# A change to a kernel

A Trainium2 kernel in raw Bass. Each change is traced through the code before it is run; then its result is given, and at the end why.

## The inputs

From the reference program:

~~~python
kernel_name = 'mk_adaln_d1_jaxref_r4_47b42b'
~~~

The reference program's inputs, by name, type and shape:

~~~text
L0_attn_input_: float32 [4, 512, 512]
L0_attn_in_proj_w: float32 [3136, 512]
L0_attn_conv1d_weight: float32 [2048, 1, 4]
L0_attn_conv1d_bias: float32 [2048]
L0_attn_z_bias: float32 [1024]
L0_attn_D: float32 [64]
L0_attn_out_proj_w: float32 [512, 1024]
L0_ffn_weight: float32 [512, 512]
L0_ffn_bias: float32 [512]
L0_c: float32 [4, 512]
L0_wmod: float32 [512, 3072]
~~~

## The kernel

This version passes the check below. Parts that the changes do not touch are left out, as marked.

~~~python
from contextlib import ExitStack
import concourse.bass as bass
from concourse import mybir
F32 = mybir.dt.float32
# ... lines 5 to 10 stand in the diff
HD = DI // NH
HG = NH // NG
KC = D // P
Q = 64
NC = L // Q
GP = NG // 2
U_TOK = 2 * Q
UPS = L // U_TOK
STEPS = GP * NB
NU = STEPS * UPS
NT = 6
KS = 4
# ... lines 23 to 27 left out
R_NEG, R_POS, R_ALL = 64, 80, 84
# ... lines 29 to 40 left out
def wait(eng, sem, count):
    if not isinstance(count, int) or count > 0:
        eng.wait_ge(sem, count)
class Shared:
    pass
def overlaid(nc, ctx, name, shape):
    with nc.sbuf_tensor(name, shape, F32R) as early:
        pass
    late = ctx.enter_context(nc.sbuf_tensor(name + "_place", shape, F32))
    return early, late
def adaln_kernel(nc, x, w_in, conv_w, conv_b, z_bias, d_skip, w_out, w_ffn, b_ffn, cond, w_mod, out):
    with ExitStack() as ctx:
        s = Shared()
        def sb(name, shape, dt=F32):
            return ctx.enter_context(nc.sbuf_tensor(name, shape, dt))
# ... lines 56 to 58 left out
        s.A, s.DB, s.XT, s.GB = (s.bank[4], s.bank[5], s.bank[0]), s.bank[1], s.bank[2], s.bank[3]
        s.ident = sb("ident", [P, P])
        s.mod_t = sb("mod_t", [P, 4, KC, NB])
        s.h_hi = sb("h_hi", [P, NB, KC, L], F32R)
        s.h_lo, h_place = overlaid(nc, ctx, "h_lo", [P, NB, KC, L])
# ... lines 64 to 77 left out
        s.ga, s.bias, s.alpha = late[:, 0:4, :, :].rearrange("p b k n -> p b (k n)"), *(
            late[:, 4 + i, :, :].rearrange("p k n -> p (k n)") for i in range(2))
# ... lines 80 to 83 left out
        s.wend = sb("wend", [P, GP, NB, UPS, 2 * HG])
# ... lines 85 to 89 left out
        with nc.Block() as block:
            @block.sync
            def _(sp):
# ... lines 93 to 95 left out
            def _(pe):
# ... lines 97 to 99 left out
            def _(act):
# ... lines 101 to 103 left out
            def _(dve):
# ... lines 105 to 107 left out
            def _(pool):
# ... lines 109 to 111 left out
    def sb(name, shape, dt=F32):
        return ctx.enter_context(nc.sbuf_tensor("t_" + name, shape, dt))
    def sem(name):
        return ctx.enter_context(nc.semaphore("t_" + name))
# ... lines 116 to 134 left out
def first_part(nc, s, outer, x, w_in, conv_w, conv_b, z_bias, d_skip, cond, w_mod):
    def sem(name):
        return outer.enter_context(nc.semaphore("p_" + name))
# ... lines 138 to 143 stand in the diff
    gs, ga = kept("gs", [P, 2, NB, KC]), kept("ga", [P, 2, NB, KC])
    with ExitStack() as ctx:
        def sb(name, shape, dt=F32):
            return ctx.enter_context(nc.sbuf_tensor("p_" + name, shape, dt))
        c4, th4, row = sb("c4", [NB, D]), sb("th4", [NB, D]), sb("row", [P, 2, D])
        wa_raw, xn2, _ = sb("wa_raw", [NH, D]), sb("xn2", [P, 2, D]), sb("pad5", [P, 4, D])
        wraw, wst = sb("wraw", [P, 2, D]), sb("wst", [P, 2, 2 * P])
        stage, hf = sb("stage", [R_ALL, 2 * HG * Q]), sb("hf", [P, 2, L])
        wm = sb("wm", [P, KC, 2 * D])
        xt, xn = sb("xt", [P, 4, D]), sb("xn", [P, 2, D])
        lstage, _ = sb("lstage", [R_ALL, 2 * U_TOK]), sb("pad2", [P, P])
        wa_hi, wa_lo, _ = sb("wa_hi", [P, KC, 3 * NH], F32R), sb("wa_lo", [P, KC, 3 * NH], F32R), sb("pad3", [P, 2, P])
        hf2 = sb("hf2", [P, 2, L])
# ... lines 157 to 163 stand in the diff
    zero_sc = sem("zero_sc")
    gate_abs, gate_v, gate_pe, gate_ready = sem("gate_abs"), sem("gate_v"), sem("gate_pe"), sem("gate_ready")
    ln_bn, ln_st, ln_eps, ln_rs, ln_n = sem("ln_bn"), sem("ln_st"), sem("ln_eps"), sem("ln_rs"), sem("ln_n")
    t_pe, h_act = sem("t_pe"), sem("h_act")
    h_lo = [sem("h_lo_pool"), sem("h_lo_dve")]
    wa_pe, wa_act, wa_dve, gpc_half = sem("wa_pe"), sem("wa_act"), sem("wa_dve"), sem("gpc_half")
    wt_pe, w_act, w_pool = sem("wt_pe"), sem("w_act"), sem("w_pool")
    a_pe, we_pe, we_ev = sem("a_pe"), sem("we_pe"), sem("we_ev")
    a_exp, a_act, a_v = ([sem(f"{n}{i}") for i in range(2)] for n in ("a_exp", "a_act", "a_v"))
    N_SMALL = 10 + 2
    A_DT, A_SUM, A_END, A_LO = 13, 14, 15, 16
    B_HI, B_EA, B_CD, B_WE = 1, 2, 3, 4
# ... lines 176 to 183 stand in the diff
    LOW_ON_DVE = (5, 7)
    ROOTS = ((0, 4), (4, 6), (6, 8), (8, 12), (12, 16))
    MOD, DTB = s.bank[6], s.bank[7]
# ... lines 187 to 192 left out
    def lows(n):
        own = sum(m in LOW_ON_DVE for m in range(n + 1))
        return n + 1 - own, own
    def wait_low(eng, n):
        on_pool, on_dve = lows(n)
        wait(eng, h_lo[0], on_pool)
        wait(eng, h_lo[1], on_dve)
# ... lines 200 to 206 left out
    MODA = MOD[:, P:3 * P]
# ... lines 208 to 215 left out
    def sync(sp):
# ... lines 217 to 227 left out
        def load_weights(t):
            if t >= 2:
                sp.wait_ge(wt_pe, 2 * (t - 2) + 2)
            first = tile_rows(0, W_TILE[t])
# ... lines 232 to 270 left out
    def store_decays(sp, pb):
        rows2 = slice(pb * P, pb * P + P)
        hi, sums, ea = (s.chain[:, pb, i, :] for i in (2, 3, 4))
# ... lines 274 to 290 left out
    def gpsimd(pool):
# ... lines 292 to 298 left out
        def constant_shapes():
# ... lines 300 to 318 left out
            pool.affine_select(out=even, in_=even, compare_op=ALU.is_ge, fill=0.0,
                               base=17, pattern=[[0, 2], [0, Q]], channel_multiplier=-1).then_inc(konst, 1)
            pool.wait_ge(konst, 8)
            pool.affine_select(out=odd, in_=odd, compare_op=ALU.is_ge, fill=0.0,
                               base=-18, pattern=[[0, 2], [0, Q]], channel_multiplier=1).then_inc(konst, 1)
        def chunk_starts():
            cmv = chunk_on[:, :].rearrange("p (c q) -> p c q", q=Q)
            pool.wait_ge(konst, 9)
            pool.affine_select(out=cmv, in_=cmv, compare_op=ALU.not_equal, fill=0.0,
                               base=0, pattern=[[0, NC], [1, Q]], channel_multiplier=0).then_inc(konst, 1)
        def low_part(n):
            b, k = n // KC, n % KC
            pool.wait_ge(h_act, n + 1)
            pool.tensor_tensor(s.h_lo[:, b, k, :], hf_of(n), s.h_hi[:, b, k, :].bitcast(F32),
                               ALU.subtract).then_inc(h_lo[0], 1)
        def roots(n):
            a, b = ROOTS[n]
            pool.wait_ge(ln_st, b)
            pool.tensor_scalar(rstd[:, a:b, 0:1], mv[:, a:b, 1:2], EPS, None, ALU.add).then_inc(ln_eps, 1)
# ... lines 338 to 340 left out
        def weights(n):
            t, w = W_TILE[n // 2], slice(2 * (n % 2), 2 * (n % 2) + 2)
            pool.wait_ge(w_act, n + 1)
            pool.tensor_tensor(s.w_lo[:, t, w, :], wst[:, n % 2, :].rearrange("p (k r) -> p k r", k=2),
                               s.w_hi[:, t, w, :].bitcast(F32), ALU.subtract).then_inc(w_pool, 1)
        constant_shapes()
        pool.wait_ge(konst, 9)
# ... lines 348 to 361 left out
        for n in range(8, 12):
            weights(n)
# ... lines 364 to 371 stand in the diff
        dve.wait_ge(ln_bn, i + 1)
        dve.bn_aggr(mv[:, i, :], st[:, i, :]).then_inc(ln_st, 1)
    def vector(dve, convolve, silu):
# ... lines 375 to 382 left out
        dve.scalar_tensor_tensor(out=c4[:, :], in0=th4[:, :], scalar=1.0, in1=c4[:, :],
                                 op0=ALU.add, op1=ALU.mult).then_inc(cond_step, 1)
        dve.wait_ge(cond_step, 3)
        dve.wait_ge(zero_sc, 1)
        dve.tensor_scalar(scT[:, :, 0:NB], MOD[:, 0:KC * NB].rearrange("p (k b) -> p k b", k=KC),
                          0.5, None, ALU.mult).then_inc(cond_step, 1)
        def modulation(n):
            dve.wait_ge(mod_pe, 1)
            dve.tensor_scalar(s.mod_t[:, n, :, :].rearrange("p (j i) b -> p j i b", j=2), early_columns((CA, SA)[n]),
                              1.0 - n % 2, None, ALU.add).then_inc(mod_ready, 1)
        def normalize(i):
            dve.wait_ge(ln_rs, rooted(i))
            if i >= 4:
                dve.wait_ge(t_pe, i - 3)
            dve.tensor_scalar(xn_of(i), x_of(i), mv[:, i, 0:1], rstd[:, i, 1:2],
                              ALU.subtract, ALU.mult).then_inc(ln_n, 1)
        def low_part(n):
            b, k = n // KC, n % KC
            dve.wait_ge(h_act, n + 1)
            dve.tensor_tensor(s.h_lo[:, b, k, :], hf_of(n), s.h_hi[:, b, k, :].bitcast(F32),
                              ALU.subtract).then_inc(h_lo[1], 1)
        for i in range(4):
# ... lines 405 to 410 stand in the diff
                          wa_hi[:, :, 64:128].bitcast(F32), ALU.subtract).then_inc(wa_dve, 1)
        for i in range(4, 7):
# ... lines 413 to 431 left out
        dve.tensor_scalar(s.gpc[:, :, :], s.gpc[:, :, :], 0.5, None, ALU.mult).then_inc(gpc_half, 1)
# ... lines 433 to 498 left out
    def decays(act, pb):
        end, hi, pl, ea = (s.chain[:, pb, i, :] for i in (1, 2, 3, 4))
# ... lines 501 to 517 left out
    def scalar(act, linear, tanh):
        act.wait_ge(d_c, 16)
        act.activation(th4[:, :], c4[:, :], ACT.Tanh, scale=0.5).then_inc(cond_step, 1)
        def make_h(n):
# ... lines 522 to 524 left out
            scale, bias = s.mod_t[:, 0, k, b:b + 1], s.mod_t[:, 1, k, b:b + 1]
# ... lines 526 to 593 left out
    def turn_rows(pe, late):
        pe.wait_ge(sec_cp, 1 + late)
        dst = MOD if late else MODA
# ... lines 597 to 599 left out
    def dt_inputs(pe, pb, q):
# ... lines 601 to 603 left out
        first = 64 - 64 * q
# ... lines 605 to 731 left out
def tile_order():
# ... lines 733 to 738 left out
    for p, (n, t) in enumerate(places):
        if n >= STEPS:
            continue
        for part in range(2):
            half = 2 * p + part
# ... lines 744 to 748 left out
TILES, PART_AT, TILE_END = tile_order()
TILE_NO = {nt: k for k, nt in enumerate(TILES)}
# ... lines 751 to 773 left out
def main_part(nc, s, outer, start, x, w_in, w_out, w_ffn, b_ffn):
    with ExitStack() as ctx:
        def sb(name, shape, dt=F32):
            return ctx.enter_context(nc.sbuf_tensor("m_" + name, shape, dt))
        def sem(name):
            return outer.enter_context(nc.semaphore("m_" + name))
        m_ = Shared()
        xs, Bt = sb("xs", [P, 2, 2, L]), sb("Bt", [P, 2, L])
        Ct, cv = sb("Ct", [P, 2, L]), sb("cv", [P, 3, L])
# ... lines 783 to 796 stand in the diff
        dd_ready = sem("dd_ready")
        in_done, lin_done, tap_done, conv_done, tanh_done, silu_done = (
# ... lines 799 to 807 stand in the diff
        NP = NWP + NWO + NWF
        m_.in_done, m_.silu_done, m_.exp_done, m_.m_done, m_.yd_done, m_.xt_done, m_.t1_done = (
            in_done, silu_done, exp_done, m_done, yd_done, xt_done, t1_done)
        m_.g_done, m_.yo_done, m_.y_out, m_.y_stored, m_.w_lo_done, m_.w_copied, m_.d_done = (
            g_done, yo_done, y_out, y_stored, w_lo_done, w_copied, d_done)
        def tok(u):
            return slice((u % UPS) * U_TOK, (u % UPS + 1) * U_TOK)
        def chunk(u, c):
            first = (u % UPS) * U_TOK + c * Q
            return slice(first, first + Q)
# ... lines 818 to 821 left out
        def rows_of(i):
            r = (i - NWP) // 2 % 4
            return slice(r * P, (r + 1) * P)
        def high_of(i):
            half = slice(2 * (i % 2), 2 * (i % 2) + 2)
            if i < NWP:
                return s.w_hi[:, W_ORDER[i % 12 // 2], half, :]
            return s.h_hi[:, (i - NWP) // 8, half, rows_of(i)]
        def low_of(i):
            half = slice(2 * (i % 2), 2 * (i % 2) + 2)
            if i < NWP:
                return s.w_lo[:, W_ORDER[i % 12 // 2], half, :]
# ... lines 834 to 839 stand in the diff
            ea_v = s.ea_d.rearrange("(b g q h) t -> b g q h t", b=NB, g=GP, q=2)
            dd_v = s.dd_d.rearrange("(b g q h) t -> b g q h t", b=NB, g=GP, q=2)
# ... lines 842 to 846 left out
            def load_decays(u):
                gp, b = u // (NB * UPS), u // UPS % NB
                for c in range(2):
                    first = R_POS + 2 * c
                    sp.dma_start(s.R[first:first + 2, u % 2, :, :].bitcast(F32).rearrange("r q (h s) -> r (q h) s", s=Q),
                                 a_v[:, b, gp, :, chunk(u, c)]).then_inc(rl_ready[u % 2], 16)
                for r in range(2):
                    first = R_NEG + HG * r
                    sp.dma_start(s.Lm[first:first + HG, u % 2, :, :].bitcast(F32),
                                 na_v[r, b, gp, :, :, tok(u)]).then_inc(rl_ready[u % 2], 16)
            def load_scales(n):
                for q in range(2):
                    for_heads = ea_v[n % NB, n // NB, q].unsqueeze(1).broadcast_to([HG, HD, L])
                    sp.dma_start(ea[:, n % 2, q, :], for_heads).then_inc(ea_ready[n % 2], 16)
            def load_skips(n):
                wait(sp, t1_done, 2 * n)
# ... lines 863 to 865 left out
            def load_weights(gp, i):
                t = W_ORDER[i]
                src = w_x[gp, t] if t < 2 else w_bc[t - 2, gp] if t < 4 else w_z[gp, t - 4]
# ... lines 869 to 872 left out
                sp.dma_start(wraw[:, i % 2, :], src).then_inc(wraw_ready[i % 2], 16)
            def load_last_weights(j):
                r, hh = j % 4, j // 4
                if j == 0:
                    sp.wait_ge(start.we_ev, 2 * UPS)
                if hh < 2:
                    src = w_out[r * P:(r + 1) * P, hh * D:(hh + 1) * D]
                else:
                    src = w_ffn[r * P:(r + 1) * P, :]
# ... lines 882 to 899 left out
            for v in range(-2, NU):
# ... lines 901 to 936 left out
                if v == 61:
# ... lines 938 to 941 left out
                    sp.dma_start(s.bias, b_ffn.rearrange("(o n) -> o n", o=1).broadcast_to([P, D])).then_inc(s.d_bias, 16)
            sp.wait_ge(d_done, 2 * NU)
# ... lines 944 to 947 left out
        def store_last(sp):
            y_v = s.y_d.rearrange("(g q p) t -> g p q t", q=2, p=P)
            sp.wait_ge(y_out, 2 * STEPS)
            sp.dma_start(y_v[GP - 1][:, :, (NB - 1) * L:NB * L], t1[:, :, :]).then_inc(y_stored, 16)
        def tensor(pe, tail):
            def project(k, part):
                n, t = TILES[k]
                if part == 0:
                    if n % NB == 0 and n >= NB:
                        pe.wait_ge(w_lo_done, (n // NB - 1) * 12 + 2 * W_ORDER.index(t) + 2)
                    if n < NB:
                        pe.wait_ge(start.w_pool, start.weights_ready(t))
# ... lines 960 to 963 left out
                    wait(pe, silu_done, k - 2)
                for m in range(6 * part, 6 * part + 6):
                    kc, w, h = m // 3, (s.w_hi, s.w_hi, s.w_lo)[m % 3], (s.h_hi, s.h_lo, s.h_hi)[m % 3]
# ... lines 967 to 969 left out
            def decay(u, q):
                if q == 0:
                    pe.wait_ge(rl_ready[u % 2], 64 * (u // 2 + 1))
                wait(pe, exp_done, 2 * u + q)
                pe.matmul(DB[:, :], s.Lm[:, u % 2, q, :], s.R[:, u % 2, q, :], start=True, stop=True).then_inc(d_done, 1)
            def turn_x(u):
                n = u // UPS
                if u % UPS == 0:
                    pe.wait_ge(silu_done, TILE_NO[n, 1] + 1)
                wait(pe, xp_done, u)
                for q in range(2):
                    ins = pe.transpose(XT[:, q * P:(q + 1) * P], xs[:, n % 2, q, tok(u)], s.ident[:, :])
                ins.then_inc(xt_done, 1)
            def turn_b(u):
                n = u // UPS
# ... lines 985 to 1002 stand in the diff
                pe.wait_ge(xw_done, u + 1)
                pe.wait_ge(bt_read, u + 1)
# ... lines 1005 to 1036 stand in the diff
                if half == 0:
                    if i < NWP:
                        pe.wait_ge(wraw_ready[raw % 2], 16 * (raw // 2 + 1))
# ... lines 1040 to 1043 left out
                wait(pe, w_copied, i)
                for k in range(2):
                    ins = pe.transpose(XT[:, k * P:(k + 1) * P], src[:, (2 * half + k) * P:(2 * half + k + 1) * P], s.ident[:, :])
                ins.then_inc(w_pe, 1)
            def alpha():
                pe.wait_ge(ones_ready, 1)
# ... lines 1050 to 1055 stand in the diff
                u = v + 2
                for sl in range(4):
                    slot = 4 * v + sl
                    if (v, sl) == (-2, 2):
                        start.turn_sections(pe)
                    if (v, sl) == (-1, 0):
# ... lines 1062 to 1074 stand in the diff
                        decay(u, 1)
                        turn_b(u)
                    if slot + 8 in PART_AT:
                        project(*PART_AT[slot + 8])
                    if sl == 1 and u < NU:
                        if slot >= 1 and piece_at(slot - 1) is not None:
                            pe.wait_ge(w_copied, piece_at(slot - 1) + 1)
                        if v in (-2, 5):
                            pe.wait_ge(start.we_ev, UPS if v < 0 else 2 * UPS)
# ... lines 1084 to 1093 stand in the diff
                    if (v, sl) == (NU - 1, 1):
                        alpha()
        def scalar(act, tail):
            def linear(k):
# ... lines 1098 to 1100 left out
                wait(act, silu_done, k - 2)
                scale, bias = (s.gpc[:, gp, o + KS - 1:o + KS], s.gpc[:, gp, o + KS:o + KS + 1]) if t < 4 else (0.5, s.gpc[:, gp, 16 + t:17 + t])
                act.activation(cv[:, k % 3, :], A[k % 3][:, :], ACT.Identity, scale=scale, bias=bias).then_inc(lin_done, 1)
# ... lines 1104 to 1109 left out
            def exponent(u, q):
                act.wait_ge(d_done, 2 * u + q + 1)
                wait(act, yd_done, u - 1)
                act.activation(M[:, u % 2, q, :], DB[:, :], ACT.Exp).then_inc(exp_done, 1)
            def spread(u):
# ... lines 1115 to 1126 stand in the diff
                act.wait_ge(w_pe, i + 1)
                if i >= NWP + NWO:
                    act.wait_ge(in_done, TILE_NO[LAST - 1, 4] + 1)
                    act.activation(s.sign[:, 2 * half:2 * half + 2, rows_of(i)], turned, ACT.Copy, scale=2.0, bias=-1.0).then_inc(w_copied, 1)
                    return
                wait(act, w_lo_done, i - 1)
                if i < 2:
                    act.wait_ge(start.w_pool, 2 * NT)
                act.activation(high_of(i), turned, ACT.Copy)
                act.activation(wst[:, half, :], XT[:, 0:256], ACT.Copy).then_inc(w_copied, 1)
            def magnitudes(r):
                act.wait_ge(s.raw_ready[NWO // 2 + r], 16)
# ... lines 1139 to 1145 stand in the diff
                    slot = 4 * v + sl
                    if (v, sl) == (-2, 2):
                        start.gate_sizes(act)
                    if (v, sl) == (-1, 0):
                        start.gate_rows(act)
                    if slot >= 1 and piece_at(slot - 1) is not None:
                        weights(piece_at(slot - 1))
                    if (v, sl) == (2, 1):
# ... lines 1154 to 1159 stand in the diff
                        exponent(u, 0)
                        spread(u)
                    if sl == 3 and u < NU:
# ... lines 1163 to 1166 left out
                    if sl == 3 and v in SIGN_AT:
                        magnitudes(SIGN_AT[v])
                    if (v, sl) in ((60, 0), (61, 0)):
# ... lines 1170 to 1172 left out
            act.activation(s.alpha, XT[:, :], ACT.Copy).then_inc(s.al_done, 1)
        def vector(dve, tail):
            def convolve(k):
# ... lines 1176 to 1178 left out
                for tap in range(KS - 2, -1, -1):
# ... lines 1180 to 1182 left out
                    ins = dve.scalar_tensor_tensor(out=cv[:, k % 3, lag:], in0=A[k % 3][:, 0:L - lag],
                                                   scalar=s.gpc[:, gp, o:o + 1], in1=cv[:, k % 3, lag:],
                                                   op0=ALU.mult, op1=ALU.add)
                    ins.then_inc(conv_done if tap == 0 else tap_done, 1)
            def silu(k):
                n, t = TILES[k]
                dve.wait_ge(tanh_done, k + 1)
                if t < 2 and n >= 2:
                    dve.wait_ge(xt_done, UPS * (n - 1))
                    dve.wait_ge(t1_done, 2 * n - 2)
                if t == 2 and n >= 2:
                    dve.wait_ge(g_done, UPS * (n - 1))
                if t == 3 and n >= 2:
                    dve.wait_ge(yo_done, UPS * (n - 1))
                if t >= 4:
                    wait(dve, y_out, 2 * n)
                    dve.wait_ge(start.a_pe, 2)
                dst = (xs[:, n % 2, 0, :], xs[:, n % 2, 1, :], Bt[:, n % 2, :], Ct[:, n % 2, :], gate[:, 0, :], gate[:, 1, :])[t]
                dve.scalar_tensor_tensor(out=dst, in0=A[k % 3][:, :], scalar=1.0, in1=cv[:, k % 3, :],
                                         op0=ALU.add, op1=ALU.mult).then_inc(silu_done, 1)
            def mix(u, q):
# ... lines 1204 to 1235 stand in the diff
                dve.wait_ge(s_part, n * (NC - 2) + w)
                dve.tensor_tensor(S[:, m % 4, :], S1[:, c, :], added, ALU.add).then_inc(s_new, 1)
            def signs(r):
# ... lines 1239 to 1241 left out
                dve.tensor_scalar(s.wdiag[:, r, :], s.ident[:, :], s.wsum[:, r:r + 1], 1.0 / D, ALU.mult, ALU.mult).then_inc(s.w_diag, 1)
            start.vector(dve, convolve, silu)
            for v in range(-2, NU):
                for sl in range(4):
                    slot = 4 * v + sl
                    if (v, sl) == (-2, 2):
                        start.mlp_columns(dve)
                    if (v, sl) == (-2, 3):
                        start.gate_values(dve)
                    if (v, sl) == (-1, 1):
                        start.skips(dve, 0)
                    if sl == 1 and 0 <= v + 1 < NU:
# ... lines 1254 to 1264 left out
                    if (v, sl) == (-1, 3):
                        start.softplus(dve, 1)
                    if (v, sl) == (0, 3):
                        start.finish_times(dve, 1)
                    if (v, sl) == (1, 3):
                        start.sums(dve, 1)
                    if (v, sl) == (2, 3):
                        start.low_sums(dve, 1)
                    if (v, sl) == (4, 3):
                        start.skips(dve, 1)
                    if sl == 3 and v - 1 in SIGN_AT:
                        signs(SIGN_AT[v - 1])
                    if (v, sl) == (NU - 1, 0):
# ... lines 1278 to 1285 stand in the diff
        def gpsimd(pool, tail):
            def weigh(u):
                n, i = u // UPS, u % UPS
                pool.wait_ge(xp_done, u + 1)
                wait(pool, st_done, u)
# ... lines 1291 to 1299 stand in the diff
                if w == 0 or w == NC - 1:
                    return
                pool.wait_ge(cd_ready[b // 2], 32)
                pool.wait_ge(s_new, n * (NC - 1) + w)
                pool.tensor_tensor(S1[:, c, :].rearrange("p (h d) -> p h d", h=HG),
                                   S[:, (m - 1) % 4, :].rearrange("p (h d) -> p h d", h=HG),
                                   cd[:, b // 2, gp, :, b % 2 * NC + w].unsqueeze(2).broadcast_to([P, HG, HD]), ALU.mult).then_inc(s_part, 1)
            def skip(n, q):
                if q == 0:
                    pool.wait_ge(silu_done, TILE_NO[n, 1] + 1)
                    pool.wait_ge(dd_ready, 32 * (n + 1))
                    wait(pool, y_stored, 16 * n)
# ... lines 1312 to 1321 stand in the diff
                pool.wait_ge(t2_done, 2 * n + q + 1)
                pool.tensor_tensor(t1[:, q, :], t1[:, q, :], gate[:, q, :], ALU.mult).then_inc(y_out, 1)
# ... lines 1324 to 1330 left out
            start.gpsimd(pool)
            for v in range(-2, NU):
# ... lines 1333 to 1338 stand in the diff
                for sl in range(2):
                    slot = 4 * v + sl
                    if slot >= 1 and piece_at(slot - 1) is not None:
                        split(piece_at(slot - 1))
                if v >= 4 and m == 0:
                    gate_out(done, 0)
                if v + 2 < NU:
                    weigh(v + 2)
                    fade(v + 2, 0)
                if v >= 4 and m == 0:
                    gate_out(done, 1)
                if v > 0 and i == (2 if n == 0 else 1):
# ... lines 1351 to 1357 stand in the diff
                    tail.low_y(pool, Step(0, v - 60))
        m_.store_last, m_.close = store_last, close
        m_.sync, m_.tensor, m_.scalar, m_.vector, m_.gpsimd = sync, tensor, scalar, vector, gpsimd
        return m_
def load_tail_y(nc, s, sp, b, t):
    y_v = s.y_d.rearrange("(k p) (b t n) -> b t p k n", p=P, b=NB, t=L // P)
    sp.dma_start(s.yt[t].rearrange("p a (k n) -> p (a k) n", n=P), y_v[b, t]).then_inc(s.d_y[t], 16)
def load_gate(s, sp, g, b):
    sp.dma_start((s.ga, s.gb)[g][:, b, :], s.g_d[g, b:b + 1, :].broadcast_to([P, D])).then_inc((s.d_ga, s.d_gb)[g][b], 16)
# ... lines 1367 to 1369 left out
def tail_part(nc, s, ctx, main, x, out):
    def sb(name, shape, dt=F32):
        return ctx.enter_context(nc.sbuf_tensor("t_" + name, shape, dt))
    def sem(name):
        return ctx.enter_context(nc.semaphore("t_" + name))
    KI, TT = DI // P, L // P
    hf, h_hi = sb("hf", [P, 2, KC, P]), sb("h_hi", [P, 2, KC, P], F32R)
    h_lo = sb("h_lo", [P, 2, KC, P], F32R)
    f1, o, small = sb("f1", [P, 2, D]), sb("o", [P, 2, D]), sb("small", [P, D])
    xn, _ = sb("xn", [P, 2, D]), sb("rest", [P, D])
    st_, mv, rstd = (small[:, a:a + 2 * n].rearrange("p (i n) -> p i n", i=2) for a, n in ((0, 6), (12, 2), (16, 3)))
    half, down = small[:, 22:23], small[:, 23:25]
# ... lines 1382 to 1386 left out
    konst, gb_read, scaled = sem("konst"), sem("gb_read"), sem("scaled")
    yhi_done, ylo_done, op_done = sem("yhi_done"), sem("ylo_done"), sem("op_done")
    gated, x2_done, bn_done, st_done, eps_done, pw_done, rs_done, xn_done = (
        sem(n) for n in ("gated", "x2_done", "bn_done", "st_done", "eps_done", "pw_done", "rs_done", "xn_done"))
    tr_done, hf_done, hhi_done, hlo_done, ffn_done, f1_done, res_done, o_done = (
        sem(n) for n in ("tr_done", "hf_done", "hhi_done", "hlo_done", "ffn_done", "f1_done", "res_done", "o_done"))
# ... lines 1393 to 1397 left out
    FIRST, LAST = Step(0, 0), Step(NB - 1, TT - 1)
# ... lines 1399 to 1435 left out
    def scalar(act):
        def normalize(st):
# ... lines 1438 to 1441 left out
            act.activation(rstd[:, st.b % 2, 2:3], down[:, st.b % 2:st.b % 2 + 1], ACT.Copy,
                           scale=rstd[:, st.b % 2, 1:2]).then_inc(rs_done, 1)
            act.wait_ge(rs_done, st.n(1, 1))
            act.activation(xn[:, st.b % 2, :], x2[:, st.b, :], ACT.Identity, scale=rstd[:, st.b % 2, 1:2],
                           bias=rstd[:, st.b % 2, 2:3]).then_inc(xn_done, 1)
        def modulated(st, k, dst):
            return act.activation(dst[:, st.b % 2, k, :], TB[st.b % 2][:, k * P:(k + 1) * P], ACT.Identity,
                                  scale=s.mod_t[:, 2, k, st.gp].unsqueeze(1), bias=s.mod_t[:, 3, k, st.gp].unsqueeze(1))
# ... lines 1450 to 1583 left out
    def total(eng, st):
# ... lines 1585 to 1663 left out
~~~

## The check

Each version is built for the chip and then run in the instruction-level simulator with its race detector on. The run must end, and the outputs must be finite and agree with the reference within bounds. A version can fail by a data race, a semaphore race, a deadlock, NaN or inf, wrong values, a read of memory that it has not written, or a refusal by the build. The simulator fills memory that was never written with NaN and refuses most reads of bytes that still belong to an earlier tile.

## Change 1, to the kernel above

~~~diff
--- before.py
+++ after.py
@@ -5,6 +5,7 @@
 F32R = mybir.dt.float32r
 ALU = mybir.AluOpType
 ACT = mybir.ActivationFunctionType
+AX = mybir.AxisListType
 P = 128
 NB, L, D = 4, 512, 512
 DI, NG, NS, NH = 1024, 8, 64, 64
@@ -138,6 +139,7 @@
     def kept(name, shape):
         return outer.enter_context(nc.sbuf_tensor("p_" + name, shape, F32))
     chunk_on = kept("chunk_on", [P, L])
+    s.own_half = kept("own_half", [P, 2])
     scT, st, mv, rstd = kept("scT", [P, KC, 32]), kept("st", [P, 16, 6]), kept("mv", [P, 16, 2]), kept("rstd", [P, 16, 2])
     half, dcol, cde = kept("half", [P, 1]), kept("dcol", [P, 1]), kept("cde", [P, 2, NC])
     grow = kept("grow", [2 * NB * KC, P])
@@ -157,7 +159,7 @@
     d_c, d_wa, d_small, d_gate = sem("d_c"), sem("d_wa"), sem("d_small"), sem("d_gate")
     d_scr, d_dd = [sem(f"d_scr{i}") for i in range(2)], [sem(f"d_dd{i}") for i in range(2)]
     d_x, d_wm, d_w = [sem(f"d_x{i}") for i in range(4)], [sem(f"d_wm{i}") for i in range(2)], [sem(f"d_w{i}") for i in range(2)]
-    konst, kcopy, zeroed = sem("konst"), sem("kcopy"), sem("zeroed")
+    konst, kcopy = sem("konst"), sem("kcopy")
     cond_step = sem("cond_step")
     mod_pe, mod_ready = sem("mod_pe"), sem("mod_ready")
     sec_pe, sec_cp = sem("sec_pe"), sem("sec_cp")
@@ -176,8 +178,8 @@
     a_skip = sem("a_skip")
     SA, CA, GA, SB, CB, GB = range(6)
     start = Shared()
-    start.d_scr, start.d_dd, start.h_lo, start.w_pool, start.zeroed, start.kcopy, start.we_ev = (
-        d_scr, d_dd, h_lo, w_pool, zeroed, kcopy, we_ev)
+    start.d_scr, start.d_dd, start.h_lo, start.w_pool, start.kcopy, start.we_ev = (
+        d_scr, d_dd, h_lo, w_pool, kcopy, we_ev)
     start.w_act, start.h_act, start.wt_pe, start.sec_pe, start.a_pe, start.d_gate, start.gpc_half = w_act, h_act, wt_pe, sec_pe, a_pe, d_gate, gpc_half
     W_TILE = (0, 1, 2, 3, 5, 4)
     W_BANK = (6, 2, 0, 5, 7, 0)
@@ -364,8 +366,6 @@
         pool.wait_ge(a_v[0], A_DT)
         for n in range(8, 16):
             low_part(n)
-        pool.wait_ge(t_pe, 16)
-        pool.memset(s.Xp[:, :, :, :], 0.0).then_inc(zeroed, 1)
     def statistics(dve, i):
         dve.wait_ge(x_ready(i), 16 * (i // 8 + 1))
         dve.bn_stats(st[:, i, :], x_of(i)).then_inc(ln_bn, 1)
@@ -405,6 +405,8 @@
             statistics(dve, i)
         for i in range(4):
             normalize(i)
+        dve.wait_ge(konst, 3)
+        dve.tensor_reduce(s.own_half[:, :], s.ident[:, :].rearrange("p (j e d) -> p e j d", e=2, d=HD), AX.XY, ALU.add)
         dve.wait_ge(gpc_half, 1)
         dve.wait_ge(wa_act, 1)
         dve.tensor_tensor(wa_lo[:, :, 64:128], s.bank[5][:, 0:KC * NH].rearrange("p (k h) -> p k h", k=KC),
@@ -783,14 +785,14 @@
         wraw, wst = sb("wraw", [P, 2, D]), sb("wst", [P, 2, 2 * P])
         cd = sb("cd", [P, 2, GP, HG, 2 * NC])
         dd = sb("dd", [P, 2, L])
-        ea, y1 = sb("ea", [P, 2, 2, L]), sb("y1", [P, 2, 2, L])
+        ea, y1 = sb("ea", [P, 2, 2, L]), sb("y1", [P, 2, NC, 2, Q])
+        y2 = sb("y2", [P, NC, 2, Q])
         M = sb("M", [P, 2, 2, HG * Q])
-        Xp, Xw = sb("Xp", [P, 2, 2 * HG, 32]), sb("Xw", [P, 2, HG * HD])
+        Xp, _, Xw = sb("Xp", [P, 2, 2 * HG * HD]), sb("pad4", [P, 8]), sb("Xw", [P, 2, HG * HD])
         BTs = sb("BTs", [P, P])
         gate = sb("gate", [P, 2, L])
         S, S1 = sb("S", [P, 4, HG * HD]), sb("S1", [P, 2, HG * HD])
         t1 = sb("t1", [P, 2, L])
-        s.Xp = Xp
         A, DB, XT, GB, YS = s.A, s.DB, s.XT, s.GB, s.pair
         cd_ready = [sem(f"cd_ready{i}") for i in range(2)]
         rl_ready, ea_ready, wraw_ready = ([sem(f"{n}{i}") for i in range(2)] for n in ("rl_ready", "ea_ready", "wraw_ready"))
@@ -799,9 +801,10 @@
             sem(n) for n in ("in_done", "lin_done", "tap_done", "conv_done", "tanh_done", "silu_done"))
         d_done, exp_done, xt_done, xp_done, xw_done, bt_done, bt_read, g_done, m_done = (
             sem(n) for n in ("d_done", "exp_done", "xt_done", "xp_done", "xw_done", "bt_done", "bt_read", "g_done", "m_done"))
-        yd_done, st_done, yo_done, s_part, s_new, yo_scaled, y1_done = (
-            sem(n) for n in ("yd_done", "st_done", "yo_done", "s_part", "s_new", "yo_scaled", "y1_done"))
+        yd_done, st_done, yo_done, s_part, s_new, yo_scaled, y1_done, y2_done, g_first = (
+            sem(n) for n in ("yd_done", "st_done", "yo_done", "s_part", "s_new", "yo_scaled", "y1_done", "y2_done", "g_first"))
         t1_done, t2_done, y_out, y_stored = (sem(n) for n in ("t1_done", "t2_done", "y_out", "y_stored"))
+        t3_done = sem("t3_done")
         w_pe, w_copied, w_lo_done = sem("w_pe"), sem("w_copied"), sem("w_lo_done")
         ones_ready = sem("ones_ready")
         LAST = STEPS - 1
@@ -834,6 +837,8 @@
             return s.h_lo[:, (i - NWP) // 8, half, rows_of(i)]
         def n_new(u, c):
             return (u // UPS) * (NC - 1) + min(2 * (u % UPS) + c + 1, NC - 1)
+        def own(e):
+            return YS[:, :, :].rearrange("p c (q x) -> p (c q) x", x=2 * P)[:, :, e * Q:(e + 1) * Q]
         def sync(sp, tail):
             a_v = s.a_d.rearrange("r (b g n) t -> r b g n t", b=NB, g=GP)
             na_v = s.a_d.rearrange("r (b g q h) t -> r b g h q t", b=NB, g=GP, q=2)
@@ -985,18 +990,19 @@
                 if u % UPS == 0:
                     pe.wait_ge(silu_done, TILE_NO[n, 2] + 1)
                 wait(pe, bt_read, u)
-                pe.transpose(GB[:, 0:P], Bt[:, n % 2, tok(u)], s.ident[:, :]).then_inc(bt_done, 1)
-            def offdiagonal(u):
-                n = u // UPS
+                pe.wait_ge(xp_done, u + 1)
+                pe.transpose(XT[:, 2 * P:3 * P], Bt[:, n % 2, tok(u)], s.ident[:, :]).then_inc(bt_done, 1)
+            def offdiagonal(u, q):
+                n, group = u // UPS, slice(64 * q, 64 * q + 64)
                 for c in range(2):
                     if u % UPS == 0 and c == 0:
                         continue
                     for j in range(2):
-                        for q in range(2):
-                            group, strip = slice(64 * q, 64 * q + 64), slice(64 * j, 64 * j + 64)
-                            ins = pe.matmul(YS[strip, q, P + Q * c:P + Q * c + Q], S[group, (2 * u + c - 1) % 4, strip],
-                                            Ct[group, n % 2, chunk(u, c)], start=True, stop=True)
-                ins.then_inc(yo_done, 1)
+                        strip = slice(64 * j, 64 * j + 64)
+                        ins = pe.matmul(YS[strip, q, P + Q * c:P + Q * c + Q], S[group, (2 * u + c - 1) % 4, strip],
+                                        Ct[group, n % 2, chunk(u, c)], start=True, stop=True)
+                if q == 0:
+                    ins.then_inc(yo_done, 1)
             def states(u):
                 if u > 0:
                     pe.wait_ge(s_new, n_new(u - 1, 1))
@@ -1005,32 +1011,34 @@
                 for q in range(2):
                     for c in range(2 if u % UPS < UPS - 1 else 1):
                         half, group = slice(64 * c, 64 * c + 64), slice(64 * q, 64 * q + 64)
-                        ins = pe.matmul(YS[group, c, 256:384], BTs[half, group], Xw[half, q, :], start=True, stop=True)
+                        ins = pe.matmul(YS[group, c, 384:512], BTs[half, group], Xw[half, q, :], start=True, stop=True)
                 ins.then_inc(st_done, 1)
             def diagonal(u):
                 wait(pe, y1_done, u)
+                wait(pe, y2_done, u)
                 pe.wait_ge(s_new, n_new(u, 1))
                 pe.wait_ge(m_done, 2 * u + 2)
                 pe.wait_ge(xp_done, u + 1)
                 for q in range(2):
-                    for e in range(2):
-                        for j in range(4):
-                            for c in range(2):
-                                half, h = slice(64 * c, 64 * c + 64), 2 * j + e
-                                ins = pe.matmul(YS[32 * j:32 * j + 32, c, q * Q:(q + 1) * Q], Xp[half, u % 2, HG * q + h, :],
-                                                M[half, u % 2, q, h * Q:(h + 1) * Q], start=(e == 0), stop=(e == 1))
+                    for j in range(4):
+                        for c in range(2):
+                            half, first = slice(64 * c, 64 * c + 64), q * P + 32 * j
+                            ins = pe.matmul(YS[32 * j:32 * j + 32, c, 2 * P * q:2 * P * q + 2 * Q], Xp[half, u % 2, first:first + 32],
+                                            M[half, u % 2, q, 2 * j * Q:2 * (j + 1) * Q], start=True, stop=True)
                 ins.then_inc(yd_done, 1)
-            def gram(u):
-                n = u // UPS
-                if u % UPS == 0:
-                    pe.wait_ge(silu_done, TILE_NO[n, 3] + 1)
-                pe.wait_ge(bt_read, u + 1)
+            def gram(u, q):
+                n, group = u // UPS, slice(64 * q, 64 * q + 64)
+                if q == 1:
+                    pe.wait_ge(g_first, u + 1)
+                else:
+                    if u % UPS == 0:
+                        pe.wait_ge(silu_done, TILE_NO[n, 3] + 1)
+                    pe.wait_ge(bt_read, u + 1)
+                    wait(pe, m_done, 2 * u)
                 for c in range(2):
-                    for q in range(2):
-                        group = slice(64 * q, 64 * q + 64)
-                        ins = pe.matmul(YS[64 * c:64 * c + 64, q, 384:384 + Q], Bt[group, n % 2, chunk(u, c)],
-                                        Ct[group, n % 2, chunk(u, c)], start=True, stop=True)
-                ins.then_inc(g_done, 1)
+                    ins = pe.matmul(GB[64 * c:64 * c + 64, q * Q:(q + 1) * Q], Bt[group, n % 2, chunk(u, c)],
+                                    Ct[group, n % 2, chunk(u, c)], start=True, stop=True)
+                ins.then_inc((g_first, g_done)[q], 1)
             def weights(i):
                 raw, half = i // 2, i % 2
                 src = wraw[:, raw % 2, :] if i < NWP else raw_of(raw - NWP // 2)
@@ -1050,6 +1058,7 @@
                 pe.wait_ge(s.w_diag, 4)
                 pe.wait_ge(w_copied, NP)
                 pe.wait_ge(xp_done, NU)
+                pe.wait_ge(bt_read, NU)
                 pe.matmul(XT[:, :], s.ones[:, :], s.wdiag.rearrange("p r n -> p (r n)"), start=True, stop=True).then_inc(s.al_pe, 1)
             start.tensor(pe, project)
             for v in range(-2, NU):
@@ -1062,13 +1071,19 @@
                         start.dt_inputs(pe, 1, 1)
                         start.gate_turn(pe)
                     if sl == 0:
+                        more = 0 <= v + 1 < NU
                         if v >= 0:
                             diagonal(v)
-                            offdiagonal(v)
-                        if 0 <= v + 1 < NU:
+                        if more:
+                            gram(v + 1, 0)
+                        if v >= 0:
+                            offdiagonal(v, 1)
+                        if more:
                             states(v + 1)
-                        if 0 <= v + 1 < NU:
-                            gram(v + 1)
+                        if v >= 0:
+                            offdiagonal(v, 0)
+                        if more:
+                            gram(v + 1, 1)
                     if sl == 2 and u < NU:
                         decay(u, 0)
                     if sl == 3 and u < NU:
@@ -1084,10 +1099,12 @@
                         turn_x(u)
                     if v >= 0 and piece_at(slot) is not None:
                         if sl == 3:
-                            pe.wait_ge(xp_done, u + 1)
+                            pe.wait_ge(xp_done, min(u + 1, NU))
+                            pe.wait_ge(bt_read, min(u + 1, NU))
                         weights(piece_at(slot))
                     if (v, sl) == (4, 3):
                         pe.wait_ge(xp_done, u + 1)
+                        pe.wait_ge(bt_read, u + 1)
                         start.end_turn(pe, 1)
                     if slot in TAIL_AT:
                         tail.project(pe, *TAIL_AT[slot])
@@ -1115,12 +1132,18 @@
                 act.wait_ge(xt_done, u + 1)
                 wait(act, yd_done, u - 1)
                 wait(act, xw_done, u - 1)
-                out = Xp[:, u % 2, :, :].rearrange("p (j e) (m d) -> p j (e m) d", e=2, d=HD)[:, :, 0:4:3, :]
-                act.activation(out, XT[:, 0:2 * P].rearrange("p (j e d) -> p j e d", e=2, d=HD), ACT.Copy).then_inc(xp_done, 1)
+                act.activation(Xp[:, u % 2, :], XT[:, 0:2 * P], ACT.Copy).then_inc(xp_done, 1)
+            def take_own(u):
+                n, i = u // UPS, u % UPS
+                act.wait_ge(yd_done, u + 1)
+                if i % 2 == 0:
+                    wait(act, t3_done, 2 * n - 2 + i // 2 + 1)
+                act.activation(y2[:, 2 * i:2 * i + 2, :, :].rearrange("p c q s -> p (c q) s"), own(0),
+                               ACT.Identity, scale=s.own_half[:, 0:1], bias=0.0).then_inc(y2_done, 1)
             def copy_b(u):
                 act.wait_ge(bt_done, u + 1)
                 wait(act, st_done, u)
-                act.activation(BTs[:, :], GB[:, 0:P], ACT.Copy).then_inc(bt_read, 1)
+                act.activation(BTs[:, :], XT[:, 2 * P:3 * P], ACT.Copy).then_inc(bt_read, 1)
             def weights(i):
                 half = i % 2
                 turned = XT[:, 0:256].rearrange("p (k r) -> p k r", k=2)
@@ -1139,7 +1162,6 @@
                 wait(act, s.w_abs, r)
                 act.activation(s.wabs, raw_of(NWO // 2 + r), ACT.Abs, accum_out=s.wsum[:, r:r + 1]).then_inc(s.w_abs, 1)
             start.scalar(act, linear, tanh)
-            act.wait_ge(start.zeroed, 1)
             for v in range(-2, NU):
                 u = v + 2
                 for sl in range(4):
@@ -1154,6 +1176,8 @@
                         start.decays(act, 1)
                     if (v, sl) == (5, 0):
                         start.end_copy(act, 1)
+                    if sl == 1 and v >= 0:
+                        take_own(v)
                     for k in due(slot, {t: 1 for t in range(NT)}):
                         linear(k)
                     if sl == 2 and u < NU:
@@ -1204,32 +1228,34 @@
                 dve.wait_ge(exp_done, 2 * u + q + 1)
                 dve.wait_ge(g_done, u + 1)
                 m = M[:, u % 2, q, :].rearrange("p (h s) -> p h s", s=Q)
-                g = YS[:, q, 384:384 + Q].unsqueeze(1).broadcast_to([P, HG, Q])
+                g = GB[:, q * Q:(q + 1) * Q].unsqueeze(1).broadcast_to([P, HG, Q])
                 dve.tensor_tensor(m, m, g, ALU.mult).then_inc(m_done, 1)
             def collect(u):
                 n, i = u // UPS, u % UPS
                 dve.wait_ge(yd_done, u + 1)
                 dve.wait_ge(yo_done, u + 1)
-                dve.wait_ge(g_done, min(u + 2, NU))
+                wait(dve, st_done, min(u + 2, NU))
                 first = 1 if i == 0 else 0
-                dst, scale = (v[:, n % 2, :, tok(u)].rearrange("p q (c s) -> p c q s", c=2) for v in (y1, ea))
-                own = YS[:, :, 0:P].rearrange("p c (q s) -> p c q s", q=2)
+                dst = y1[:, n % 2, 2 * i:2 * i + 2, :, :]
+                flat = dst.rearrange("p c q s -> p (c q) s")
+                scale = ea[:, n % 2, :, tok(u)].rearrange("p q (c s) -> p c q s", c=2)
                 off = YS[:, :, P:2 * P].rearrange("p q (c s) -> p c q s", c=2)
                 if i == 0:
                     dve.wait_ge(ea_ready[n % 2], 32 * (n // 2 + 1))
                     wait(dve, y_out, 2 * n - 2)
-                    dve.tensor_copy(dst[:, 0, :, :], own[:, 0, :, :])
+                    dve.tensor_scalar(flat[:, 0:2, :], own(1)[:, 0:2, :], s.own_half[:, 1:2], None, ALU.mult).then_inc(yo_scaled, 1)
                 dve.tensor_tensor(dst[:, first:, :, :], off[:, first:, :, :], scale[:, first:, :, :], ALU.mult).then_inc(yo_scaled, 1)
-                dve.wait_ge(yo_scaled, u + 1)
-                dve.tensor_tensor(dst[:, first:, :, :], own[:, first:, :, :], dst[:, first:, :, :], ALU.add).then_inc(y1_done, 1)
+                dve.wait_ge(yo_scaled, u + n + 2)
+                dve.scalar_tensor_tensor(out=flat[:, 2 * first:, :], in0=own(1)[:, 2 * first:, :], scalar=s.own_half[:, 1:2],
+                                         in1=flat[:, 2 * first:, :], op0=ALU.mult, op1=ALU.add).then_inc(y1_done, 1)
             def update(u, c):
                 n, w, m = u // UPS, 2 * (u % UPS) + c, 2 * u + c
                 if w == NC - 1:
                     return
                 dve.wait_ge(st_done, u + 1)
                 wait(dve, yd_done, u)
-                dve.wait_ge(g_done, u + 1)
-                added = YS[:, c, 256:384]
+                wait(dve, yo_done, u)
+                added = YS[:, c, 384:512]
                 if w == 0:
                     dve.tensor_copy(S[:, m % 4, :], added).then_inc(s_new, 1)
                     return
@@ -1278,8 +1304,9 @@
                         tail.residual(dve, Step(0, 0))
         def close(dve):
             dve.wait_ge(y1_done, NU)
-            dve.wait_ge(t1_done, 2 * STEPS)
-            dve.tensor_tensor(t1[:, :, :], t1[:, :, :], y1[:, LAST % 2, :, :], ALU.add).then_inc(t2_done, 2)
+            dve.wait_ge(t3_done, 2 * STEPS)
+            total = t1[:, :, :].rearrange("p q (m s) -> p q m s", s=Q)
+            dve.tensor_tensor(total, total, y1[:, LAST % 2, :, :, :].rearrange("p m q s -> p q m s"), ALU.add).then_inc(t2_done, 2)
             dve.wait_ge(t2_done, 2 * STEPS)
             dve.wait_ge(silu_done, len(TILES))
             dve.tensor_tensor(t1[:, :, :], t1[:, :, :], gate[:, :, :], ALU.mult).then_inc(y_out, 2)
@@ -1291,9 +1318,9 @@
                 if u == 0:
                     pool.wait_ge(start.kcopy, 4)
                 pool.wait_ge(start.we_ev, UPS if u < 2 * UPS else 2 * UPS)
-                src = Xp[:, u % 2, :, :].rearrange("p (j e) (m d) -> p j (e m) d", e=2, d=HD)[:, :, 0:4:3, :]
-                w = s.wend[:, n // NB, n % NB, i, :].rearrange("p (j e) -> p j e", e=2).unsqueeze(3).broadcast_to([P, HG, 2, HD])
-                pool.tensor_tensor(Xw[:, :, :].rearrange("p q (j e d) -> p (q j) e d", e=2, d=HD), src, w, ALU.mult).then_inc(xw_done, 1)
+                src = Xp[:, u % 2, :].rearrange("p (h d) -> p h d", d=HD)
+                w = s.wend[:, n // NB, n % NB, i, :].unsqueeze(2).broadcast_to([P, 2 * HG, HD])
+                pool.tensor_tensor(Xw[:, :, :].rearrange("p q (h d) -> p (q h) d", d=HD), src, w, ALU.mult).then_inc(xw_done, 1)
             def fade(u, c):
                 n, b, gp = u // UPS, u // UPS % NB, u // (UPS * NB)
                 w, m = 2 * (u % UPS) + c, 2 * u + c
@@ -1312,10 +1339,18 @@
                     start.wait_low(pool, 4 * NB - 1)
                 pool.tensor_tensor(t1[:, q, :], xs[:, n % 2, q, :], dd[:, q, :], ALU.mult).then_inc(t1_done, 1)
             def sum_up(n, q):
+                total = t1[:, q, :].rearrange("p (m s) -> p m s", s=Q)
+                pool.wait_ge(t3_done, 2 * n + 2)
                 if q == 0:
                     pool.wait_ge(y1_done, UPS * (n + 1))
+                pool.tensor_tensor(total, total, y1[:, n % 2, :, q, :], ALU.add).then_inc(t2_done, 1)
+            def sum_own(n, half):
+                m = slice(half * NC // 2, (half + 1) * NC // 2)
+                total = t1[:, :, :].rearrange("p q (m s) -> p q m s", s=Q)[:, :, m, :]
+                pool.wait_ge(y2_done, UPS * n + 2 * half + 2)
+                if half == 0:
                     pool.wait_ge(t1_done, 2 * n + 2)
-                pool.tensor_tensor(t1[:, q, :], t1[:, q, :], y1[:, n % 2, q, :], ALU.add).then_inc(t2_done, 1)
+                pool.tensor_tensor(total, total, y2[:, m, :, :].rearrange("p m q s -> p q m s"), ALU.add).then_inc(t3_done, 1)
             def gate_out(n, q):
                 if q == 0:
                     pool.wait_ge(silu_done, TILE_NO[n, 4] + 1)
@@ -1333,6 +1368,8 @@
                 n, i = v // UPS, v % UPS
                 done, m = v // UPS - 1, v % UPS
                 if v >= 4 and m == 0:
+                    sum_own(done, 1)
+                    sum_up(done, 0)
                     sum_up(done, 1)
                 if 0 <= v + 1 < NU:
                     fade(v + 1, 1)
@@ -1351,7 +1388,10 @@
                     skip(n, 0)
                     skip(n, 1)
                 if v >= 0 and i == UPS - 1 and n < LAST:
-                    sum_up(n, 0)
+                    sum_own(n, 0)
+                if v == NU - 1:
+                    sum_own(n, 0)
+                    sum_own(n, 1)
                 if v in (60, 61):
                     if v == 61:
                         pool.wait_ge(w_pe, NWP + NWO + 4)
~~~

### Trace

1. Hunks in order. `AX` is added. `s.own_half` [P,2] is kept. Semaphore `zeroed` and the `memset` of `Xp` go, with their `t_pe` 16 wait. DVE gains a `tensor_reduce` of `ident`. In `main_part`, `y1` is reshaped, `y2` added, `Xp` shrinks, and `pad4` precedes `Xw`. New semaphores are `y2_done`, `g_first` and `t3_done`. `turn_b` moves from `GB` to `XT[:, 256:384]`, `gram` from `YS` to `GB`, and states to `YS` columns 384:512. `diagonal` writes 128 columns per pair of heads. `take_own` on ACT reads `YS`. `collect`, `update`, `close`, `weigh`, `sum_up` and `sum_own` change counts and views.

2. `own_half`: HD = 1024/64 = 16, so 128 columns are j=4, e=2, d=16. Reducing XY over (j,d) of the identity gives 1 where the partition's head has parity e. The reduce carries no increment, but VectorE is strict FIFO and later increments of the same engine (`m_done`, ahead of `yd_done`) stand between it and ACT's read. Closed.

3. Diagonal geometry: `Xp[half, u%2, q*128+32j : +32]` against M columns 128j to 128j+128 writes rows 32j:32j+32 of bank c at 256q to 256q+128. Even heads are valid in the first 64 columns, odd heads in the next 64. `own(0)` and `own(1)` pick those, and `own_half` zeroes the other parity. Bank layout is diagonal 0:128, off 128:256, diagonal 256:384, states 384:512, with no overlap. The values are right.

4. Row tiles: `diagonal` and `states` send rows 64c to bank c, and `offdiagonal(q)` sends rows 64q to bank q, so each YS bank sees one row tile. Both grams write GB from different row tiles, but q=1 has `pe.wait_ge(g_first, u + 1)`. Closed by that line within a unit, and from one unit to the next by `wait(pe, m_done, 2 * u)`.

5. Counts: `yo_scaled` is u+n+2. For u=0 it is 2, for u=3 it is 5, for u=4 (n=1) it is 7, each equal to units plus starts. `t3_done` in `take_own(4)` needs 1, given by `sum_own(0,0)` at v=3. `take_own(6)` needs 2, given by `sum_own(0,1)` at v=4. `take_own(60)` needs 29 and `take_own(62)` needs 30, both from step 14. The last `t3_done` is 32 = 2*STEPS. No cycle is seen here.

6. XT sharing: pieces fall only in sl 3 and sl 0, as Pool's `for sl in range(2)` over `slot - 1` shows. `turn_b(u)` waits `xp_done` u+1, and sl 3 pieces wait `bt_read`. `turn_x(u)` follows `gram(u-1,0)`, which waits `bt_read` u. Closed.

7. Does `take_own` share a bank with a running writer? ACT waits only `yd_done` u+1 (and `t3_done` at even i), then reads both YS banks. PE, after `diagonal(v)`, issues `gram(v+1,0)` into GB and then `offdiagonal(v,1)` into YS bank 1, `states(v+1)` into both and `offdiagonal(v,0)` into bank 0. None waits for `y2_done`; only the next `diagonal` does. Columns differ, banks and partitions do not. The Trainium skill's PSUM page says two engines on one bank and quadrant at once raise PSUM_COLLISION, even at disjoint columns. DVE's `collect` waits `yo_done` and `st_done` for the PE writes, but `take_own` waits neither. `collect(v)` and `take_own(v)` also read both banks with no order between them. This stays open as a bank conflict.

8. Layout against `first_part`, whose buffers share these bytes after `kept`. Early offsets: `wm` 36864, `xt` 53248, `xn` 61440, `lstage` 65536, `pad2` 66560, `wa_hi` 67072, `wa_lo` 70144, `pad3` 73216, `hf2` 74240 to 78336. Old late offsets: M 53248, `Xp` 61440, `Xw` 65536 (over `lstage`), `BTs` 66560 (over `pad2`), `gate` 67072 (over `wa_hi`, `wa_lo`), `S` 71168, `S1` 73216, `t1` 74240.

9. New late offsets: `y2` 53248, M 57344, `Xp` 65536 to 67584, `pad4` 32 bytes, `Xw` 67616 to 68640, `BTs` 68640 to 69152, `gate` 69152 to 73248, `S` 73248, `S1` 75296, `t1` 76320. `Xw` and `BTs` now lie inside `wa_hi`.

10. When is `wa_hi` last read? `gate`, which covered it before, is written only after `dve.wait_ge(start.a_pe, 2)`. PE runs `start.dt_inputs(pe, 1, 1)` at (v, sl) = (-1, 0). The body is left out, but the `first = 64 - 64 * q` window fits the 192-column weights, and `a_pe` 2 marks the second block's end.

11. Who writes those bytes earlier? Pool at v=-2 runs `weigh(0)`, with waits on `xp_done` 1, `kcopy` 4 and `we_ev` UPS, then writes `Xw`. ACT's `copy_b(0)` belongs to u=0, waits `bt_done` 1, and writes `BTs`. Neither waits `a_pe` 2. On PE, `turn_x(0)` and `turn_b(0)` come before the (-1, 0) inputs, so both writes may precede or overlap the read of `wa_hi`. In the old layout those writes met `lstage` (guarded by `kcopy`) and `pad2`. Nothing printed orders the new pair.

12. `Xp[:, 0]` now covers `lstage`, while the `kcopy` wait in `weigh(0)` comes after `spread(0)` has written. The copying engine is left out, so this is open. `Xp[:, 1]` covers 512 bytes of `wa_hi`, but `turn_x(1)` follows the inputs on PE and `xt_done` 2 orders it. `S` over `hf2` is ordered through `xw_done` and `st_done`, after Pool's low parts.

13. Weighing: the arithmetic, counts and row tiles hold. Two groups of unordered pairs remain: the early `Xw`/`BTs` writes against the PE read of `wa_hi`, met at v=-1 at the latest, and `take_own` against PE writes and DVE reads in YS from v=0. Both are orderings that no wait supplies, so the race detector is expected to report before values are compared. The forecast is a data race.

Verdict before the run: it fails with a data race (chance of passing: 12 in 100).

### Result

The version failed with a data race.

~~~text
RaceCondition: Single-core race (core 0)
READ(p_wa_hi) without proper synchronization with prior op WRITE(m_Xw) which is Pool instruction #54, but this READ is only synchronized with Pool instructions through #53.
Prior Instruction I-11757 :  PL TensorTensor wait:S[p_we_ev]>=4 out=[dt.float32@m_Xw_set:[[256, 128], [1, 256]]] in=[dt.float32@m_Xp_set:[[512, 128], [1, 256]], dt.float32@wend_set:[[1024, 128], [1, 16], [0, 16]]] op=AluOpType.mult  update:S[m_xw_done]++1
Current Instruction I-1084 :  PE Matmult out=[dt.float32@pair_set+512:[[1024, 128], [1, 512]]] in=[dt.float32r@h_hi_set+6656:[[8192, 128], [1, 512]], dt.float32r@p_wa_hi_set+192:[[768, 128], [1, 128]]] start_tensor_calc=False stop_tensor_calc=False tile_size=(128, 128) tile_position=(0, 0) 
~~~

## Trying a fix

Step 11 found this. Pool instruction #54 is `weigh(0)` writing `m_Xw` after `we_ev` 4; the racing PE matmul reads `p_wa_hi` from element 192, likely in `start.dt_inputs(pe, 1, 1)`. `BTs` has the same slip. Both need bytes outside `wa_hi`, as before the change.

~~~diff
--- before.py
+++ after.py
@@ -787,11 +787,12 @@
         dd = sb("dd", [P, 2, L])
         ea, y1 = sb("ea", [P, 2, 2, L]), sb("y1", [P, 2, NC, 2, Q])
-        y2 = sb("y2", [P, NC, 2, Q])
         M = sb("M", [P, 2, 2, HG * Q])
-        Xp, _, Xw = sb("Xp", [P, 2, 2 * HG * HD]), sb("pad4", [P, 8]), sb("Xw", [P, 2, HG * HD])
+        Xp, S = sb("Xp", [P, 2, 2 * HG * HD]), sb("S", [P, 4, HG * HD])
+        Xw = sb("Xw", [P, 2, HG * HD])
         BTs = sb("BTs", [P, P])
         gate = sb("gate", [P, 2, L])
-        S, S1 = sb("S", [P, 4, HG * HD]), sb("S1", [P, 2, HG * HD])
+        S1 = sb("S1", [P, 2, HG * HD])
         t1 = sb("t1", [P, 2, L])
+        y2 = sb("y2", [P, NC, 2, Q])
         A, DB, XT, GB, YS = s.A, s.DB, s.XT, s.GB, s.pair
         cd_ready = [sem(f"cd_ready{i}") for i in range(2)]
~~~

`Xp` and `S` fill 61440 to 65536 over `xn`; `Xw`, `BTs` and `gate` regain their old offsets. `S1`, `t1` and `y2` follow, and their first writes come through `s_new`, `wait_low` or `yd_done`, behind the old readers. The end falls from 80416 to 80384, so space holds. Risks are the left-out tail overlays and the pair of step 7, which the patch leaves alone; a pass is still the likelier outcome. Chance of passing: 77 in 100.

The patched version failed with a data race.

~~~text
PsumBankConflict: PSUM bank conflict (core 0): Activation READ(pair) and the earlier PE WRITE(pair) both use PSUM bank 6, partitions 0-31, and nothing orders them: the earlier instruction is PE instruction #314 and engine Activation is only synchronized with PE instructions through #305. Two engines may not access one 2048-byte PSUM bank within the same 32-partition quadrant at the same time, reads included and whether or not their bytes overlap (here partitions 0-63 on PE and 0-127 on Activation): the bank is one single-ported RAM per partition and the hardware does not arbitrate. On trn2 the NEFF runs to completion and NRT reports TRAINIUM_NC_ERROR_TYPE_PSUM_COLLISION (NRT_EXEC_COMPLETED_WITH_ERR, code 1004), a colliding read can return corrupted data and a colliding Activation or DVE write is mostly dropped; measured for every pairing of a PE write, an Activation read or write and a DVE read or write in one block, clean across quadrants and across banks. Order the two with a semaphore wait, or put them on different banks. (neuron-cc's scheduler fences such pairs, in a pass concour
~~~

### A second try, on top of the first

The first fault is gone and one that it hid now shows: the bank pair of step 7. ACT's READ of `pair` is `take_own`, which waits `yd_done` and so knows PE only through #305. The earlier PE WRITE is #314, on bank 6. Counted from unit 0's `diagonal`, `gram(1, 0)` takes #306 and #307, `offdiagonal(0, 1)` two more, `states(1)` #310 to #313, and `offdiagonal(0, 0)` #314 and #315; its first strip is partitions 0-63. `yo_done` u+1 follows every YS write until the next `diagonal`, so `take_own` has to wait for it. The message counts reads too, and `collect` and `update` read the same banks on DVE. Both must follow `y2_done`; DVE's earlier reads are already ordered through `y1_done`, `s_new` and `diagonal`. The end of the message is cut.

~~~diff
--- before.py
+++ after.py
@@ -1138,4 +1138,5 @@
                 n, i = u // UPS, u % UPS
                 act.wait_ge(yd_done, u + 1)
+                act.wait_ge(yo_done, u + 1)
                 if i % 2 == 0:
                     wait(act, t3_done, 2 * n - 2 + i // 2 + 1)
@@ -1236,4 +1237,5 @@
                 dve.wait_ge(yd_done, u + 1)
                 dve.wait_ge(yo_done, u + 1)
+                dve.wait_ge(y2_done, u + 1)
                 wait(dve, st_done, min(u + 2, NU))
                 first = 1 if i == 0 else 0
@@ -1257,4 +1259,5 @@
                 wait(dve, yd_done, u)
                 wait(dve, yo_done, u)
+                wait(dve, y2_done, u)
                 added = YS[:, c, 384:512]
                 if w == 0:
~~~

Per unit, PE finishes its YS writes, ACT reads, DVE reads, and the next `diagonal` follows all three. `update(v + 1, c)` needs `y2_done` v+1, which `take_own(v)` gives. The risk is a deadlock: ACT now stands at slot 1 until `gram(v + 1, 0)` has its C tile, whose `tanh` slot is left out. It is likely at slot 0 or earlier. A bank pair in the left-out tail is the smaller risk. Chance of passing: 72 in 100.

The patched version passed the check.

The last run confirms both repairs together under the check; the patched version was not run on a chip. No run tested the waits on `y2_done` alone. "Both must follow `y2_done`" is too strong: ACT and DVE need an order, and the reverse would also order them. "Both need bytes outside `wa_hi`" is too strong as well: an order from the last read of `wa_hi` to the writes of `Xw` and `BTs` would also do, if it closed no cycle. That the new places of `S`, `S1`, `t1` and `y2` come behind the last early accesses rests in part on left-out lines; the run that passed reported nothing there. Slot 0 for `tanh` was a guess at left-out lines. The patch cures both faults and gives up the overlap of `take_own` with the PE writes and DVE reads of `YS`.

## Why change 1 failed

Two phases that share bytes need an order from the early phase's last read to the late phase's first write. Before the change the layout gave it: `Xw` lay over `lstage`, guarded by `kcopy`, `BTs` over `pad2`, and only `gate`, behind `start.a_pe` 2, lay over `wa_hi`. The Trainium skill's architecture page calls unsynchronised access to one memory a real hazard: a chip could multiply by overwritten weights.

The second fault has its own rule, from the Trainium skill's PSUM page: two engines may not touch one bank and quadrant at once, reads against reads included, even at disjoint columns. Before the change no ACT instruction read `YS` in this loop's printed lines, and DVE waited for `g_done`, which followed the unit's PE writes to those banks. `take_own` added a third engine there without such a wait.

The trace in hindsight. Steps 8, 9 and 11 decided the first fault: the byte offsets, recounted, hold, and step 11 named the `Xw` write against the PE read of `wa_hi`. Step 10 leaned on the left-out body of `dt_inputs` and on a guess about `a_pe`; the message's operands bear out the read.

Step 7 found the second fault, which the first run did not reach and the second reported. It also named the pair of reads by `collect` and `take_own`, which no message named; the patched version orders that pair too.

Step 12's doubt about `Xp` over `lstage` drew no report, and the patched version has `Xp` at 61440 to 63488, away from it. The `BTs` overlap is gone too.

To carry over. When a change adds, shrinks or pads a buffer in a region that an earlier phase also uses, recompute its byte range and that of every buffer behind it, and for each new overlap find what orders the last early access before the first late write. When it adds an access to a PSUM bank, order that access against those of every other engine to the same bank and 32-partition quadrant, reads included.
